# Conditional processing of the last two expert tiles, a revised end-of-kernel wait, and an earlier start for part of the expert weight splitting

A Trainium2 kernel in raw Bass, reviewed for correctness before it was run.

## The reference

~~~python
import numpy as np
import jax
import jax.numpy as jnp
def _softmax(x, axis=-1):
    return jax.nn.softmax(x, axis=axis)
def _gelu(x):
    return jax.nn.gelu(x, approximate=True)
def _silu(x):
    return jax.nn.silu(x)
def _sigmoid(x):
    return jax.nn.sigmoid(x)
def _layernorm(x, axis=-1, eps=1e-05):
    m = jnp.mean(x, axis=axis, keepdims=True)
    v = jnp.var(x, axis=axis, keepdims=True)
    return (x - m) / jnp.sqrt(v + eps)
def _scatter_add(tgt, idx, src, axis=0):
    return tgt.at[idx].add(src)
def _segment_sum(src, seg, n):
    return jax.ops.segment_sum(src, seg, n)
kernel_name = 'mk_adaln_ffn_d1_seqx_r4_41576d'
def setup_inputs(seed: int=0):
    np.random.seed(seed)
    _w = jnp.asarray
    def _rec_inputs():
        import jax
        import jax.numpy as jnp
        _rk = jax.random.key(seed)
        x = -7.109e-05 + 0.9999 * jax.random.normal(jax.random.fold_in(_rk, 1), (2, 1024, 256), jnp.float32)
        _lenS = 1024 - jax.random.randint(jax.random.fold_in(_rk, 7), (2,), 0, max(1, 1024 // 4) + 1, jnp.int32)
        _lenS2 = 1024 - jax.random.randint(jax.random.fold_in(_rk, 8), (2,), 0, max(1, 1024 // 4) + 1, jnp.int32)
        cond_1024 = -0.00356592 + 0.997978 * jax.random.normal(jax.random.fold_in(_rk, 11), (2, 256), jnp.float32)
        return (x, cond_1024)
    x, cond_1024 = _rec_inputs()
    def _L0_cond_setup():
        import jax, jax.numpy as jnp
        import numpy as np
        N, T, D, H = (128, 128, 256, 256)
        key = jax.random.key(seed)
        k1, k2, k3, k4 = jax.random.split(key, 4)
        x = jax.random.normal(k1, (N, T, D), dtype=jnp.float32)
        h0 = jax.random.normal(k2, (N, H), dtype=jnp.float32)
        Wx = jax.random.normal(k3, (D, H), dtype=jnp.float32) / np.sqrt(D)
        Wh = jax.random.normal(k4, (H, H), dtype=jnp.float32) / np.sqrt(H)
        b = jnp.zeros((H,), dtype=jnp.float32)
        return {'x': x, 'h0': h0, 'Wx': Wx, 'Wh': Wh, 'b': b}
    _L0_cond_all = _L0_cond_setup()
    _L0_cond_in = {k: v for k, v in _L0_cond_all.items() if k in ('Wx', 'Wh', 'b')}
    del _L0_cond_all
    def _L0_ffn_setup():
        import jax, jax.numpy as jnp
        import numpy as np
        D_MODEL = 256
        N_EXPERTS = 8
        TOP_K = 2
        HIDDEN = 4 * D_MODEL
        key = jax.random.key(seed)
        ks = jax.random.split(key, 6)
        B, S = (2, 512)
        x = jax.random.normal(ks[0], (B, S, D_MODEL), dtype=jnp.float32)
        shared_w1 = jax.random.normal(ks[1], (HIDDEN, D_MODEL), dtype=jnp.float32) * 0.02
        shared_w2 = jax.random.normal(ks[2], (D_MODEL, HIDDEN), dtype=jnp.float32) * 0.02
        experts_w1 = jax.random.normal(ks[3], (N_EXPERTS, HIDDEN, D_MODEL), dtype=jnp.float32) * 0.02
        experts_w2 = jax.random.normal(ks[4], (N_EXPERTS, D_MODEL, HIDDEN), dtype=jnp.float32) * 0.02
        gate_w = jax.random.normal(ks[5], (N_EXPERTS, D_MODEL), dtype=jnp.float32) * 0.02
        return {'x': x, 'shared_w1': shared_w1, 'shared_w2': shared_w2, 'experts_w1': experts_w1, 'experts_w2': experts_w2, 'gate_w': gate_w}
    _L0_ffn_all = _L0_ffn_setup()
    _L0_ffn_in = {k: v for k, v in _L0_ffn_all.items() if k in ('shared_w1', 'shared_w2', 'experts_w1', 'experts_w2', 'gate_w')}
    del _L0_ffn_all
    return {'x': x, 'cond_1024': cond_1024, 'L0_cond_Wx': _L0_cond_in['Wx'], 'L0_cond_Wh': _L0_cond_in['Wh'], 'L0_cond_b': _L0_cond_in['b'], 'L0_ffn_shared_w1': _L0_ffn_in['shared_w1'], 'L0_ffn_shared_w2': _L0_ffn_in['shared_w2'], 'L0_ffn_experts_w1': _L0_ffn_in['experts_w1'], 'L0_ffn_experts_w2': _L0_ffn_in['experts_w2'], 'L0_ffn_gate_w': _L0_ffn_in['gate_w']}
def reference(x, cond_1024, L0_cond_Wx, L0_cond_Wh, L0_cond_b, L0_ffn_shared_w1, L0_ffn_shared_w2, L0_ffn_experts_w1, L0_ffn_experts_w2, L0_ffn_gate_w):
    import jax
    import jax.numpy as jnp
    def _L0_cond_ref(x, h0, Wx, Wh, b):
        import jax, jax.numpy as jnp
        import numpy as np
        N, T, D, H = (128, 128, 256, 256)
        xp = jnp.einsum('ntd,dh->nth', x, Wx) + b
        def step(prev_h, xp_t):
            next_h = jnp.tanh(xp_t + prev_h @ Wh)
            return (next_h, next_h)
        _, h = jax.lax.scan(step, h0, jnp.swapaxes(xp, 0, 1))
        return jnp.swapaxes(h, 0, 1)
    def _L0_ffn_ref(x, shared_w1, shared_w2, experts_w1, experts_w2, gate_w):
        import jax, jax.numpy as jnp
        import numpy as np
        D_MODEL = 256
        N_EXPERTS = 8
        TOP_K = 2
        HIDDEN = 4 * D_MODEL
        B, S, D = x.shape
        T = B * S
        x_flat = x.reshape(T, D)
        shared = jnp.einsum('td,dh->th', x_flat, shared_w1.T)
        shared = jnp.einsum('th,hd->td', jax.nn.silu(shared), shared_w2.T)
        gate_logits = x_flat @ gate_w.T
        top_k_gates, top_k_idx = jax.lax.top_k(gate_logits, TOP_K)
        top_k_gates = jax.nn.softmax(top_k_gates, axis=1)
        gates = jnp.zeros((T, N_EXPERTS), dtype=x.dtype)
        gates = gates.at[jnp.arange(T)[:, None], top_k_idx].set(top_k_gates)
        h = jnp.einsum('td,ehd->teh', x_flat, experts_w1)
        expert_out = jnp.einsum('teh,edh->ted', jax.nn.silu(h), experts_w2)
        selected = jnp.einsum('ted,te->td', expert_out, gates)
        return (shared + selected).reshape(B, S, D)
    x = x + _L0_ffn_ref(_L0_cond_ref(x, cond_1024, L0_cond_Wx, L0_cond_Wh, L0_cond_b), L0_ffn_shared_w1, L0_ffn_shared_w2, L0_ffn_experts_w1, L0_ffn_experts_w2, L0_ffn_gate_w)
    return x
_drawn_inputs = setup_inputs
def setup_inputs(seed=0):
    import zlib
    import numpy as np
    out = dict(_drawn_inputs(seed))
    spreads = {'L0_cond_b': (0.0, 0.395)}
    factors = {'cond_1024': 8.0}
    for name, (base, spread) in spreads.items():
        noise = np.random.default_rng([zlib.crc32(name.encode()), seed]).standard_normal(out[name].shape)
        drawn = base * np.exp(spread * noise) if base else spread * noise
        out[name] = jnp.asarray(drawn.astype(out[name].dtype))
    for name, factor in factors.items():
        out[name] = (out[name] * factor).astype(out[name].dtype)
    return out
~~~

## The kernel before

This version passed the check below.

Parts that the change does not touch are left out, as marked.

~~~python
from contextlib import ExitStack
import numpy as np
import concourse.bass as bass
from concourse import mybir
F32 = mybir.dt.float32
F16 = mybir.dt.float16
BF16 = mybir.dt.bfloat16
U32 = mybir.dt.uint32
ALU = mybir.AluOpType
ACT = mybir.ActivationFunctionType
AX = mybir.AxisListType
P = 128
B, T, D = 2, 1024, 256
HID = 1024
E = 8
SHARED = 0
TOP = 2
K = D // P
Q = HID // P
NTOK = B * T
C = P // B
L = T // C
COLS = C * B
SPECULATIVE_ROUNDS = 3
TOLERANCE = 2.0 ** -18
EXPECTED_SAME = P * K * (COLS - B)
TILES = NTOK // P
SLOT_TILES = (TOP * NTOK + E * (P - 1)) // P
ALL_TILES = TILES + SLOT_TILES
ROW = D + 2
BANK = 512
HALVES = HID // BANK
TPB = BANK // P
WCOLS = K * HID + Q * D
MATRIX = WCOLS // 2
CHUNK = BANK
CHUNKS = WCOLS // CHUNK
FFNS = E + 1
EXPONENT = 14
STATE_SCALE = float(2 ** EXPONENT)
LEAST_MAX = 2.0 ** -40
EXPONENT_MASK = 0x7F800000
SCALE_BITS = float((EXPONENT + 2 * 127) << 23)
UP_UNSCALE = 2.0 ** (-2 * EXPONENT)
HIDDEN_SCALE = 1.0 / D
DOWN_UNSCALE = D * 2.0 ** (-2 * EXPONENT)
RING = 4
SORT_FROM = RING
SORT_TILES = TILES // 2
BOUND_BATCHES = ((0, 3), (3, 6), (6, 9))
def build(nc, x_cols, x_rows, h0_cols, wx, wh, bias, weights, gate_cols, out):
    ctx = ExitStack()
    with ctx:
        def sb(name, shape, dt=F32):
            return ctx.enter_context(nc.sbuf_tensor(name, shape, dt))
        def sem(name):
            return ctx.enter_context(nc.semaphore(name))
        sorted_rows = nc.dram_tensor("sorted_rows", [SLOT_TILES * P, ROW], F32).ap()
        w_slots = sb("w_slots", [P, FFNS * CHUNKS + 1, CHUNK])
        w_split = w_slots[:].rearrange("p s c -> p (s c)").bitcast(F16)
        bound = sb("bound", [P, FFNS, 2])
        bound_all = sb("bound_all", [P, FFNS, 2])
        w_pow = sb("w_pow", [P, FFNS, 2])
        w_scale = sb("w_scale", [P, FFNS, 2])
        ffn_scales = sb("ffn_scales", [P, 3, FFNS])
        tile_scales = sb("tile_scales", [P, ALL_TILES, 3])
        states = sb("states", [P, K, L + 1, COLS])
# ... lines 68 to 141 left out
        Z = [[ctx.enter_context(nc.psum_tensor(f"z{p}{m}", [P, BANK], F32)) for m in range(K)] for p in range(2)]
        TR = [ctx.enter_context(nc.psum_tensor(f"tr{h}", [P, BANK], F32)) for h in range(HALVES)]
        PY = ctx.enter_context(nc.psum_tensor("py", [P, BANK], F32))
        PX = ctx.enter_context(nc.psum_tensor("px", [P, BANK], F32))
# ... lines 146 to 177 left out
        GENERAL_ROUNDS = C - SPECULATIVE_ROUNDS
# ... lines 179 to 184 left out
        def _(sp):
            sp.dma_start(wx_sb, wx).then_inc(wx_in, 16)
            for n in range(NTOK // BANK):
                sp.dma_start(xT[:, :, n * BANK:(n + 1) * BANK], x_cols[n]).then_inc(x_in[n], 16)
                if n == 0:
                    sp.dma_start(bias_sb[:], bias).then_inc(bias_in, 16)
            sp.dma_start(wh_sb, wh).then_inc(wh_in, 16)
            sp.dma_start(states[:, :, 0, 0:B], h0_cols).then_inc(h0_in, 16)
            sp.dma_start(gate_sb[:], gate_cols).then_inc(gate_in, 16)
            for f in range(FFNS):
                sp.dma_start(w_slots[:, f * CHUNKS + 1:(f + 1) * CHUNKS + 1].rearrange("p s c -> p (s c)"),
                             weights[f]).then_inc(w_in[f], 16)
            sp.wait_ge(pad_ok, 3)
            sp.dma_start(sorted_rows.rearrange("(t p) r -> p t r", p=P),
                         pad_row[:].unsqueeze(1).broadcast_to([P, SLOT_TILES, ROW])).then_inc(padded, 16)
            sp.dma_start(out[NTOK:NTOK + P, :], pad_row[:, 0:D]).then_inc(padded_out, 16)
            sp.wait_ge(recurrence_over, 1)
            x_tiles = x_rows.rearrange("(t p) d -> t p d", p=P)
            out_tiles = out.rearrange("(t p) d -> t p d", p=P)
            def tile_of(dram, t):
                return dram[bass.ds(t, 1), :, :].rearrange("a p d -> (a p) d")
            for g in range(2):
                sp.dma_start(x_res[:, g], x_tiles[g]).then_inc(x_res_in[g], 16)
            def store(g, u, more):
                sp.wait_ge(summed, g + 1)
                sp.dma_start(tile_of(out_tiles, g), ys[:, u]).then_inc(stored[u], 16)
                if more:
                    sp.dma_start(x_res[:, u % 2], tile_of(x_tiles, g + 2)).then_inc(x_res_in[u % 2], 16)
            with sp.Fori(0, TILES // RING - 1) as i:
                for u in range(RING):
                    store(i * RING + u, u, True)
            sorted_tiles = sorted_rows.rearrange("(t p) r -> t p r", p=P)
            def load(t, u, refill):
                if refill:
                    sp.wait_ge(xs_mm, t - RING + 1)
                    sp.sem_inc(sp_waited, 1)
                    sp.wait_ge(idx_ok, t - RING + 1)
                sp.dma_start(xs[:, u], tile_of(sorted_tiles, t)).then_inc(xs_in[u], 16)
            sp.wait_ge(tiles_ok, 1)
            for u in range(RING):
                sp.wait_ge(sorted_ok[u], 16 * TOP * TILES // RING)
            for t in range(RING):
                load(t, t, False)
            for u in range(RING):
                store(TILES - RING + u, u, u < RING - 2)
            with sp.Fori(1, SLOT_TILES // RING) as i:
                for u in range(RING):
                    load(i * RING + u, u, True)
            for t in range(SLOT_TILES // RING * RING, SLOT_TILES):
                load(t, t % RING, True)
            sp.wait_ge(added, 16 * SLOT_TILES)
        @block.gpsimd
        def _(pool):
            nc.gpsimd.memset(identity[:], 0.0).then_inc(identity_ok, 1)
            nc.gpsimd.memset(before[:], 1.0).then_inc(identity_ok, 1)
            nc.gpsimd.memset(pad_row[:], 0.0).then_inc(pad_ok, 1)
            nc.gpsimd.memset(ones[:], 1.0).then_inc(consts, 1)
            pool.wait_ge(identity_ok, 2)
            nc.gpsimd.affine_select(out=identity[:], in_=identity[:], compare_op=ALU.not_equal, fill=1.0,
                                    base=0, pattern=[[-1, P]], channel_multiplier=1).then_inc(identity_ok, 1)
            nc.gpsimd.affine_select(out=before[:], in_=before[:], compare_op=ALU.is_gt, fill=0.0,
                                    base=0, pattern=[[1, P]], channel_multiplier=-1).then_inc(consts, 1)
            for to, pattern, start, per_partition in (
                    (iota_e[:], [[1, E]], 0, 0), (iota_full[:], [[P, TILES]], 0, 0),
                    (iota_tile[:], [[1, SLOT_TILES]], 0, 0), (token_no[:], [[P, TILES]], 0, 1)):
                nc.gpsimd.iota(to, pattern=pattern, base=start, channel_multiplier=per_partition,
                               allow_small_or_imprecise_dtypes=True).then_inc(consts, 1)
            pool.wait_ge(pad_ok, 1)
            nc.gpsimd.iota(pad_row[:, D:D + 1], pattern=[[1, 1]], base=NTOK, channel_multiplier=1,
                           allow_small_or_imprecise_dtypes=True).then_inc(pad_ok, 2)
            def waited(semaphore, value):
                pool.wait_ge(semaphore, value)
                pool.sem_inc(pool_waited, 1)
            def reduce_bounds(n, ready):
                start, end = BOUND_BATCHES[n]
                pool.wait_ge(bound_ok[n], ready)
                nc.gpsimd.partition_all_reduce(bound_all[:, start:end].rearrange("p f m -> p (f m)"),
                                               bound[:, start:end].rearrange("p f m -> p (f m)"),
                                               P, bass.bass_isa.ReduceOp.max).then_inc(bound_all_ok, 1)
            reduce_bounds(0, 1)
            reduce_bounds(1, 1)
            pool.wait_ge(routed, 1)
            def sort(t, u):
                waited(row_ok, t + 1)
                nc.gpsimd.tensor_copy(hr[:, u, :, D:ROW], meta[:, bass.ds(t, 1)].rearrange("p a k c -> p (a k) c")).then_inc(row_copied, 1)
                nc.gpsimd.tensor_copy(slot_idx[:, u], slots_u[:, bass.ds(t, 1)].rearrange("p a k -> p (a k)")).then_inc(row_copied, 1)
                waited(row_copied, t * 2 + 2)
                for k in range(TOP):
                    nc.gpsimd.indirect_dma_start(
                        out=sorted_rows, out_offset=bass.IndirectOffsetOnAxis(slot_idx[:, u, k:k + 1], 0),
                        in_=hr[:, u, k], in_offset=None).then_inc(sorted_ok[u], 16)
            pool.wait_ge(padded, 16)
            for t in range(RING):
                sort(t, t)
            reduce_bounds(2, 2 * (BOUND_BATCHES[2][1] - BOUND_BATCHES[2][0]))
            with pool.Fori(1, TILES // RING) as i:
                for u in range(RING):
                    waited(sorted_ok[u], i * (16 * TOP))
                    sort(i * RING + u, u)
            def add(t, u):
                waited(idx_ok, t + 1)
                waited(y_ok, t + (TILES + 1))
                nc.gpsimd.indirect_dma_start(
                    out=out, out_offset=bass.IndirectOffsetOnAxis(token_idx[:, u:u + 1], 0),
                    in_=ys[:, u], in_offset=None, compute_op=ALU.add).then_inc(added, 16)
                waited(added, t * 16 + 16)
            pool.wait_ge(padded_out, 16)
            for u in range(RING):
                pool.wait_ge(stored[u], 16 * TILES // RING)
            with pool.Fori(0, SLOT_TILES // RING) as i:
                for u in range(RING):
                    add(i * RING + u, u)
            for t in range(SLOT_TILES // RING * RING, SLOT_TILES):
                add(t, t % RING)
        @block.vector
        def _(dve):
            links = [0]
            def link(instruction):
                links[0] += 1
                instruction.then_inc(chain, 1)
                dve.wait_ge(chain, links[0])
            nc.vector.memset(states[:, :, 0, B:COLS], 0.0).then_inc(start_ok, 1)
            def next_start(h, count, started):
                for k in range(K):
                    dve.wait_ge(h[k], count)
                nc.vector.tensor_copy(states[:, :, 0, B:COLS], states[:, :, L, 0:COLS - B]).then_inc(started, 1)
            def find_largest(f):
                dve.wait_ge(w_in[f], 16)
                raw = w_slots[:, f * CHUNKS + 1:(f + 1) * CHUNKS + 1].rearrange("p (m s) c -> p m (s c)", m=2)
                return nc.vector.tensor_reduce(bound[:, f], raw, AX.X, ALU.max, apply_absolute_value=True)
            def find_scales(n):
                start, end = BOUND_BATCHES[n]
                dve.wait_ge(bound_all_ok, n + 1)
                flat = lambda v: v[:, start:end].rearrange("p f m -> p (f m)")
                link(nc.vector.tensor_scalar_max(flat(bound), flat(bound_all), LEAST_MAX))
                link(nc.vector.tensor_scalar(flat(w_pow).bitcast(U32), flat(bound).bitcast(U32),
                                             EXPONENT_MASK, None, ALU.bitwise_and))
                link(nc.vector.tensor_scalar(flat(w_scale).bitcast(U32), flat(w_pow).bitcast(U32),
                                             -1.0, SCALE_BITS, ALU.mult, ALU.add))
                nc.vector.tensor_scalar_mul(ffn_scales[:, 0, start:end], w_pow[:, start:end, 0], UP_UNSCALE)
                nc.vector.tensor_scalar_mul(ffn_scales[:, 1, start:end], w_scale[:, start:end, 0], HIDDEN_SCALE)
                link(nc.vector.scalar_tensor_tensor(ffn_scales[:, 2, start:end], w_pow[:, start:end, 0],
                                                    DOWN_UNSCALE, w_pow[:, start:end, 1], ALU.mult, ALU.mult))
            def split(c):
                f, m = c // CHUNKS, c % CHUNKS // (CHUNKS // 2)
                high, low = (w_split[:, (2 * c + part) * CHUNK:(2 * c + part + 1) * CHUNK] for part in range(2))
                scale = w_scale[:, f, m:m + 1]
                if c:
                    dve.wait_ge(split_ok, c)
                link(nc.vector.tensor_scalar(high, w_slots[:, c + 1], scale, None, ALU.mult))
                nc.vector.scalar_tensor_tensor(low, w_slots[:, c + 1], scale, high, ALU.mult, ALU.subtract).then_inc(split_ok, 1)
            for f in range(0, 3):
                last = find_largest(f)
            last.then_inc(bound_ok[0], 1)
            find_scales(0)
            link(nc.vector.tensor_copy(tile_scales[:, 0:TILES].rearrange("p t s -> p s t"),
                                       ffn_scales[:, :, 0:1].broadcast_to([P, 3, TILES])))
            for c in range(0, CHUNKS):
                split(c)
            next_start(h_ok, L, start_ok)
            for f in range(3, 6):
                last = find_largest(f)
            last.then_inc(bound_ok[1], 1)
            for c in range(CHUNKS, 2 * CHUNKS):
                split(c)
            next_start(h_ok, 2 * L, start_ok)
            find_scales(1)
            for c in range(2 * CHUNKS, 4 * CHUNKS):
                split(c)
            for k in range(K):
                dve.wait_ge(h_ok[k], SPECULATIVE_ROUNDS * L)
            link(nc.vector.tensor_sub(drift, states[:, :, L, 0:COLS - B], states[:, :, 0, B:COLS]))
            link(nc.vector.tensor_mul(drift_ok, drift, drift))
            link(nc.vector.tensor_scalar(drift, drift_ok, TOLERANCE ** 2, None, ALU.is_le))
            nc.vector.tensor_reduce(same_count[:], drift, AX.XY, ALU.add).then_inc(drift_counted, 1)
            dve.wait_ge(drift_summed, 1)
            nc.vector.tensor_copy(same_count_u[:], PY[:, 0:1]).then_inc(drift_known, 1)
            dve.wait_ge(drift_known, 1)
            same = dve.value_load(same_count_u[0:1, 0:1], min_val=0, max_val=EXPECTED_SAME)
            with dve.If(same != EXPECTED_SAME):
                next_start(h_ok, SPECULATIVE_ROUNDS * L, start_ok_general)
                with dve.Fori(1, GENERAL_ROUNDS) as r:
                    next_start(h_ok_general, r * L, start_ok_general)
            dve.engine_nop()
            def states_low(g, source, p):
                dve.wait_ge(x_hi_ok, g + 1)
                nc.vector.scalar_tensor_tensor(x_lo[:, p], source, STATE_SCALE, x_hi[:, p],
                                               ALU.mult, ALU.subtract).then_inc(x_lo_ok, 1)
            def shared_states(g):
                return states[:, :, bass.ds(g + 1, 1), :].rearrange("p k a n -> p k (a n)")
            def hidden_low(g):
                for h in range(HALVES):
                    dve.wait_ge(h_hi_ok, g * HALVES + (h + 1))
                    part = slice(h * TPB, (h + 1) * TPB)
                    nc.vector.scalar_tensor_tensor(
# ... lines 380 to 382 left out
            def residual(g):
                u = g % RING
                dve.wait_ge(x_res_in[u % 2], 16 * (g // 2 + 1))
                dve.wait_ge(y_ok, g + 1)
                nc.vector.tensor_add(ys[:, u], ys[:, u], x_res[:, u % 2]).then_inc(summed, 1)
            def index(t, u, n, again):
                dve.wait_ge(xs_in[u], n)
                if again:
                    dve.wait_ge(added, (t - RING + 1) * 16)
                nc.vector.tensor_copy(token_idx[:, u:u + 1], xs[:, u, D:D + 1])
                nc.vector.tensor_mul(y_scale[:, u:u + 1], xs[:, u, D + 1:D + 2],
                                     tile_scales[:, bass.ds(t + TILES, 1), 2:3].rearrange("p a n -> p (a n)")).then_inc(idx_ok, 1)
            def route_gap():
                dve.wait_ge(logits_mm, 1)
                link(nc.vector.tensor_copy(logits, PX[:, 0:TILES * E].rearrange("p (t e) -> p t e", e=E)))
                for t in range(TILES):
# ... lines 399 to 401 left out
            def route_choice():
# ... lines 403 to 407 left out
                link(last)
                dve.wait_ge(consts, 6)
                for k in range(TOP):
                    last = nc.vector.tensor_tensor(
# ... lines 412 to 417 left out
            def route_gates():
                dve.wait_ge(exp_ok, 1)
                link(nc.vector.tensor_scalar_add(denom, exp_gap, 1.0))
                link(nc.vector.reciprocal(meta[:, :, 0, 1], denom))
# ... lines 422 to 424 left out
            def route_slots():
                dve.wait_ge(prefix_mm, 1)
                nc.vector.tensor_copy(earlier, PX[:, P:2 * P].rearrange("p (t e) -> p e t", e=E))
                prefix = nc.vector.tensor_copy(per_tile, PX[:, 2 * P:3 * P].rearrange("p (t e) -> p e t", e=E))
                prefix.then_inc(prefix_read, 1)
                dve.wait_ge(prefix_read, 1)
                flat = lambda v: v.rearrange("p e t -> p (e t)")
                link(nc.vector.tensor_tensor_scan(flat(running), flat(restart), flat(per_tile), 0.0, ALU.mult, ALU.add))
                link(nc.vector.tensor_tensor(filled, running[:, :, TILES - 1:TILES].broadcast_to([P, E, TILES]),
                                             iota_full[:].unsqueeze(1).broadcast_to([P, E, TILES]), ALU.is_gt))
                link(nc.vector.tensor_reduce(tiles_of, filled, AX.X, ALU.add))
                link(nc.vector.tensor_tensor_scan(tiles_upto, ones[:, 0:E], tiles_of, 0.0, ALU.mult, ALU.add))
                nc.vector.tensor_copy(used_u, tiles_upto[:, E - 1:E])
                nc.vector.tensor_tensor(ended, tiles_upto.unsqueeze(1).broadcast_to([P, SLOT_TILES, E]),
                                        iota_tile[:].unsqueeze(2).broadcast_to([P, SLOT_TILES, E]), ALU.is_le)
                link(nc.vector.tensor_sub(base, tiles_upto, tiles_of))
                link(nc.vector.tensor_scalar_mul(tiles_upto, base, float(P)))
# ... lines 442 to 446 left out
                link(last)
                link(nc.vector.tensor_reduce(slots.rearrange("p k t -> p (k t)"), masked, AX.X, ALU.add))
                for k in range(TOP):
                    last = nc.vector.tensor_copy(slots_u[:, :, k], slots[:, k])
                last.then_inc(routed, 1)
            def route_tiles():
                link(nc.vector.tensor_reduce(expert_of, ended, AX.X, ALU.add))
                link(nc.vector.tensor_scalar_min(expert_of, expert_of, float(E - 1)))
                nc.vector.tensor_scalar_add(expert_u, expert_of, 1.0)
                link(nc.vector.tensor_tensor(is_expert, expert_of.unsqueeze(2).broadcast_to([P, SLOT_TILES, E]),
                                             iota_e[:].unsqueeze(1).broadcast_to([P, SLOT_TILES, E]), ALU.is_equal))
                for n in range(3):
                    link(nc.vector.tensor_mul(scale_parts, is_expert,
                                              ffn_scales[:, n, 1:FFNS].unsqueeze(1).broadcast_to([P, SLOT_TILES, E])))
                    last = nc.vector.tensor_reduce(tile_scales[:, TILES:ALL_TILES, n], scale_parts, AX.X, ALU.add)
                    if n < 2:
                        link(last)
                last.then_inc(tiles_ok, 1)
            for g in range(2):
                states_low(g, shared_states(g), g)
            split_done = [4 * CHUNKS]
            def split_upto(end):
                for c in range(split_done[0], end):
                    split(c)
                split_done[0] = end
            route_gap()
            route_choice()
            for g in range(TILES):
                hidden_low(g)
                if g + 2 < TILES:
                    states_low(g + 2, shared_states(g + 2), g % 2)
                else:
                    states_low(g + 2, PX[:, 0:D].rearrange("p (k n) -> p k n", k=K), g % 2)
                if g >= 1:
                    residual(g - 1)
                if g == 0:
                    route_gates()
                elif g == 1:
                    route_slots()
                elif g == 6:
                    find_scales(2)
                    route_tiles()
                elif g < TILES - 1:
                    done = g - 2 if g < 6 else g - 3
                    split_upto(4 * CHUNKS + -(-(FFNS - 4) * CHUNKS * (done + 1) // (TILES - 4)))
            residual(TILES - 1)
            index(0, 0, 16, False)
            def expert(t, u, n, again, fetch=True, index_next=True):
                hidden_low(t + TILES)
                if fetch:
                    states_low(t + (TILES + 2), PX[:, 0:D].rearrange("p (k n) -> p k n", k=K), u % 2)
                if index_next:
                    index(t + 1, (u + 1) % RING, n, again)
            for t in range(RING):
                expert(t, t, 16 * ((t + 1) // RING + 1), t + 1 >= RING)
            with dve.Fori(1, SLOT_TILES // RING) as i:
                for u in range(RING):
                    expert(i * RING + u, u, i * 16 + 16 * ((u + 1) // RING + 1), True)
            for t in range(SLOT_TILES // RING * RING, SLOT_TILES):
                expert(t, t % RING, 16 * ((t + 1) // RING + 1), True, fetch=t + 2 < SLOT_TILES, index_next=t + 1 < SLOT_TILES)
        @block.scalar
        def _(act):
            act.wait_ge(bias_in, 16)
            for n in range(NTOK // BANK):
                for m in range(K):
                    act.wait_ge(xproj_mm, n * K + m + 1)
                    nc.scalar.activation(xproj[:, m, n * BANK:(n + 1) * BANK], Z[n % 2][m][:], ACT.Identity,
                                         bias=bias_sb[:, m:m + 1]).then_inc(xproj_ok, 1)
            def steps(z, h, r):
                with act.Fori(0, L // 2) as i:
                    for u in range(2):
                        for m in range(K):
                            act.wait_ge(z[m], i * 2 + (r * L + u + 1))
                            nc.scalar.activation(column(m, i * 2 + u + 1), Z[u][m][:, 0:COLS], ACT.Tanh).then_inc(h[m], 1)
            for r in range(SPECULATIVE_ROUNDS):
# ... lines 522 to 524 left out
            act.wait_ge(drift_known, 1)
            same = act.value_load(same_count_u[0:1, 0:1], min_val=0, max_val=EXPECTED_SAME)
            with act.If(same != EXPECTED_SAME):
                with act.Fori(0, GENERAL_ROUNDS) as r:
                    steps(z_mm_general, h_ok_general, r)
                for k in range(K):
# ... lines 531 to 546 left out
            def tile_scale(g, n):
                return tile_scales[:, bass.ds(g, 1), n:n + 1].rearrange("p a n -> p (a n)")
            def silu(g, p):
                for h in range(HALVES):
                    act.wait_ge(up_mm, g * HALVES + (h + 1))
# ... lines 552 to 556 left out
            def transposed(g):
                for h in range(HALVES):
# ... lines 559 to 562 left out
                    nc.scalar.mul(hT_hi[:, h * TPB:(h + 1) * TPB].rearrange("p q n -> p (q n)"), TR[h][:],
                                  tile_scale(g, 1)).then_inc(h_hi_ok, 1)
            def sorted_in(t, p):
                act.wait_ge(xs_mm, t + 1)
                nc.scalar.mul(x_hi[:, p].rearrange("p k n -> p (k n)"), PX[:, 0:D], STATE_SCALE).then_inc(x_hi_ok, 1)
            def free_ys(g, u, stores, adds):
                if stores is not None:
                    act.wait_ge(stored[u], stores)
                if adds is not None:
                    act.wait_ge(added, adds)
            def iteration(g, u, phase, silu_next=True, sort=None, fetch="shared", stores=None, adds=None, find=None):
                def sort_row(v):
                    t, s, again = sort
# ... lines 576 to 578 left out
                    nc.scalar.copy(hr[:, s + v, :, 0:D],
                                   PX[:, 0:D].unsqueeze(1).broadcast_to([P, TOP, D])).then_inc(row_ok, 1)
                if sort is not None:
                    sort_row(0)
# ... lines 583 to 588 left out
                elif fetch == "sorted":
                    act.wait_ge(up_mm, (g + 1) * HALVES)
                    sorted_in(g + (2 - TILES), u % 2)
                if sort is not None:
                    sort_row(1)
                if find is not None:
                    find_bound(find)
                act.wait_ge(down_mm, g + 1)
                free_ys(g, u, stores, adds)
                if phase == "shared":
                    nc.scalar.mul(ys[:, u], PY[:, 0:D], tile_scale(g, 2)).then_inc(y_ok, 1)
                else:
                    act.wait_ge(idx_ok, g - (TILES - 1))
                    nc.scalar.mul(ys[:, u], PY[:, 0:D], y_scale[:, u:u + 1]).then_inc(y_ok, 1)
            act.wait_ge(split_ok, 1)
            silu(0, 0)
            for g in range(RING):
                iteration(g, g, "shared", find=g)
            for g in range(SORT_FROM, SORT_FROM + SORT_TILES):
                t = 2 * (g - SORT_FROM)
                u = g % RING
                iteration(g, u, "shared", sort=(t, t % RING, None if t < RING else 16 * TOP * (t // RING)),
                          stores=16 * (g // RING), find=g if g < 2 * (BOUND_BATCHES[2][1] - BOUND_BATCHES[2][0]) else None)
            act.wait_ge(tiles_ok, 1)
            for g in range(SORT_FROM + SORT_TILES, TILES):
                u = g % RING
                iteration(g, u, "shared", fetch="shared" if g + 2 < TILES else "sorted", stores=16 * (g // RING))
            for u in range(RING):
                iteration(TILES + u, u, "sorted", fetch="sorted", stores=16 * (TILES // RING))
            with act.Fori(1, SLOT_TILES // RING) as i:
                for u in range(RING):
                    iteration(i * RING + (TILES + u), u, "sorted", fetch="sorted", adds=i * (16 * RING) + 16 * (u + 1 - RING))
            for t in range(SLOT_TILES // RING * RING, SLOT_TILES):
                iteration(TILES + t, t % RING, "sorted", silu_next=t + 1 < SLOT_TILES,
                          fetch="sorted" if t + 2 < SLOT_TILES else None, adds=16 * (t - RING + 1))
        @block.tensor
        def _(pe):
            pe.wait_ge(wx_in, 16)
            for n in range(NTOK // BANK):
                pe.wait_ge(x_in[n], 16)
                for m in range(K):
                    if n >= 2:
                        pe.wait_ge(xproj_ok, (n - 2) * K + m + 1)
                    for k in range(K):
                        last = nc.tensor.matmul(Z[n % 2][m][:], wx_sb[:, k, m * P:(m + 1) * P],
                                                xT[:, k, n * BANK:(n + 1) * BANK], start=k == 0, stop=k == K - 1)
                    last.then_inc(xproj_mm, 1)
            pe.wait_ge(identity_ok, 3)
            pe.wait_ge(wh_in, 16)
            pe.wait_ge(h0_in, 16)
            pe.wait_ge(xproj_ok, K * NTOK // BANK)
            def inject(p, j):
                for m in range(K):
                    nc.tensor.matmul(Z[p][m][:, 0:COLS], identity[:], xproj[:, m, bass.ds(j * COLS, COLS)],
                                     start=True, stop=False)
            def router(start, end):
                for t in range(start, end):
                    for k in range(K):
                        last = nc.tensor.matmul(PX[:, t * E:(t + 1) * E], states[:, k, t + 1], gate_sb[:, k],
                                                start=k == 0, stop=k == K - 1)
                return last
            def pair(z, h, r, i, first, final, route=False):
                for u in range(2):
                    for k in range(K):
# ... lines 653 to 678 left out
            pe.wait_ge(consts, 6)
            nc.tensor.matmul(PY[:, 0:1], ones[:], same_count[:], start=True, stop=True).then_inc(drift_summed, 1)
            pe.wait_ge(drift_known, 1)
            same = pe.value_load(same_count_u[0:1, 0:1], min_val=0, max_val=EXPECTED_SAME)
# ... lines 683 to 692 left out
            pe.sem_inc(recurrence_over, 1)
            def up(g, p, f, first=False):
                pe.wait_ge(x_hi_ok, g + 1)
                pe.wait_ge(x_lo_ok, g + 1)
                if not first:
                    pe.wait_ge(hidden_ok, (g - 1) * HALVES)
                for h in range(HALVES):
# ... lines 700 to 704 left out
                    last.then_inc(up_mm, 1)
            def turn(g, first=False):
                for h in range(HALVES):
                    pe.wait_ge(hidden_ok, g * HALVES + (h + 1))
# ... lines 709 to 713 left out
                    last.then_inc(tr_mm, 1)
            def down(g, f, first=False):
                if not first:
                    pe.wait_ge(y_ok, g)
# ... lines 718 to 725 left out
                last.then_inc(down_mm, 1)
            def sorted_columns(t, u, n):
                pe.wait_ge(xs_in[u], n)
                pe.wait_ge(x_lo_ok, t + TILES)
                for k in range(K):
                    last = nc.tensor.transpose(PX[:, k * P:(k + 1) * P], xs[:, u, k * P:(k + 1) * P], identity[:])
                last.then_inc(xs_mm, 1)
            def rows(t):
# ... lines 734 to 737 left out
                last.then_inc(row_mm, 1)
            pe.wait_ge(split_ok, CHUNKS)
            up(0, 0, SHARED, first=True)
            turn(0, first=True)
# ... lines 742 to 753 left out
            for g in range(SORT_FROM, SORT_FROM + SORT_TILES):
                rows(2 * (g - SORT_FROM))
                turn(g)
                up(g + 1, (g + 1) % 2, SHARED)
                rows(2 * (g - SORT_FROM) + 1)
                down(g, SHARED)
            pe.wait_ge(tiles_ok, 1)
            pe.wait_ge(row_ok, TILES)
            def expert(t):
                return pe.value_load(expert_u[0:1, bass.ds(t, 1)], min_val=1, max_val=E)
            for g in range(SORT_FROM + SORT_TILES, TILES - 2):
                turn(g)
                up(g + 1, (g + 1) % 2, SHARED)
                down(g, SHARED)
            turn(TILES - 2)
            up(TILES - 1, 1, SHARED)
            sorted_columns(0, 0, 16)
            down(TILES - 2, SHARED)
            turn(TILES - 1)
            pe.wait_ge(split_ok, FFNS * CHUNKS)
            up(TILES, 0, expert(0))
            sorted_columns(1, 1, 16)
            down(TILES - 1, SHARED)
            def iteration(t, u, n_in, up_next=True, fetch=True):
                turn(TILES + t)
                if up_next:
                    up(TILES + t + 1, (u + 1) % 2, expert(t + 1))
                if fetch:
                    sorted_columns(t + 2, (u + 2) % RING, n_in)
                down(TILES + t, expert(t))
            with pe.Fori(0, SLOT_TILES // RING) as i:
                for u in range(RING):
                    iteration(i * RING + u, u, i * 16 + 16 * (1 + (u + 2) // RING))
            for t in range(SLOT_TILES // RING * RING, SLOT_TILES):
                iteration(t, t % RING, 16 * ((t + 2) // RING + 1), up_next=t + 1 < SLOT_TILES, fetch=t + 2 < SLOT_TILES)
def kernel(**inputs):
    import numpy as _np
    import concourse.bacc as _bacc
    from concourse import mybir as _mybir
    from concourse.bass_utils import run_bass_kernel_spmd as _run
    a = {n: _np.asarray(v) for n, v in inputs.items()}
    x = a["x"].reshape(B, C, L, D)
    w1 = _np.concatenate([a["L0_ffn_shared_w1"][None], a["L0_ffn_experts_w1"]])
    w2 = _np.concatenate([a["L0_ffn_shared_w2"][None], a["L0_ffn_experts_w2"]])
    w1 = w1.reshape(E + 1, HID, K, P).transpose(0, 3, 2, 1).reshape(E + 1, P, K * HID)
    w2 = w2.reshape(E + 1, D, Q, P).transpose(0, 3, 2, 1).reshape(E + 1, P, Q * D)
    laid = {
        "x_cols": x.transpose(3, 2, 1, 0).reshape(K, P, NTOK // BANK, BANK).transpose(2, 1, 0, 3),
        "x_rows": x.transpose(2, 1, 0, 3).reshape(NTOK, D),
        "h0_cols": a["cond_1024"].reshape(B, K, P).transpose(2, 1, 0),
# ... lines 804 to 808 left out
    }
    nc = _bacc.Bacc("TRN2", target_bir_lowering=False, num_devices=1)
    arrays, args = {}, []
    for name, v in laid.items():
        arrays[name] = _np.ascontiguousarray(v)
        args.append(nc.dram_tensor(name, v.shape, _mybir.dt.from_np(v.dtype), kind="ExternalInput").ap())
    rows = NTOK + P
    args.append(nc.dram_tensor("out", (rows, D), F32, kind="ExternalOutput").ap())
# ... lines 817 to 821 left out
~~~

## The change

The expert phase is sized for the worst case of 39 slot tiles, but routing rarely fills more than 37. The change runs tiles 0 to 36 always and puts tiles 37 and 38 behind a runtime test of the routed tile count `used_u` on Pool, DVE, ACT and PE, so the usual run skips two tiles of FFN work. SP now ends by waiting for its own last loads, because Pool already waits for each scatter-add. Four more weight chunks are split during the recurrence, and the rest are spread evenly over the shared-FFN iterations.

~~~diff
--- before.py
+++ after.py
@@ -25,8 +25,9 @@
 TOLERANCE = 2.0 ** -18
 EXPECTED_SAME = P * K * (COLS - B)
 TILES = NTOK // P
 SLOT_TILES = (TOP * NTOK + E * (P - 1)) // P
+COMMON_TILES = SLOT_TILES // 4 * 4 + 1
 ALL_TILES = TILES + SLOT_TILES
 ROW = D + 2
 BANK = 512
 HALVES = HID // BANK
@@ -46,8 +47,9 @@
 DOWN_UNSCALE = D * 2.0 ** (-2 * EXPONENT)
 RING = 4
 SORT_FROM = RING
 SORT_TILES = TILES // 2
+EARLY_CHUNKS = 4 * CHUNKS + 4
 BOUND_BATCHES = ((0, 3), (3, 6), (6, 9))
 def build(nc, x_cols, x_rows, h0_cols, wx, wh, bias, weights, gate_cols, out):
     ctx = ExitStack()
     with ctx:
@@ -231,9 +233,10 @@
                 for u in range(RING):
                     load(i * RING + u, u, True)
             for t in range(SLOT_TILES // RING * RING, SLOT_TILES):
                 load(t, t % RING, True)
-            sp.wait_ge(added, 16 * SLOT_TILES)
+            for t in range(COMMON_TILES, SLOT_TILES):
+                sp.wait_ge(xs_in[t % RING], 16 * (t // RING + 1))
         @block.gpsimd
         def _(pool):
             nc.gpsimd.memset(identity[:], 0.0).then_inc(identity_ok, 1)
             nc.gpsimd.memset(before[:], 1.0).then_inc(identity_ok, 1)
@@ -280,8 +283,10 @@
             with pool.Fori(1, TILES // RING) as i:
                 for u in range(RING):
                     waited(sorted_ok[u], i * (16 * TOP))
                     sort(i * RING + u, u)
+            pool.wait_ge(tiles_ok, 1)
+            used = pool.value_load(used_u[0:1, 0:1], min_val=1, max_val=SLOT_TILES)
             def add(t, u):
                 waited(idx_ok, t + 1)
                 waited(y_ok, t + (TILES + 1))
                 nc.gpsimd.indirect_dma_start(
@@ -293,10 +298,13 @@
                 pool.wait_ge(stored[u], 16 * TILES // RING)
             with pool.Fori(0, SLOT_TILES // RING) as i:
                 for u in range(RING):
                     add(i * RING + u, u)
-            for t in range(SLOT_TILES // RING * RING, SLOT_TILES):
+            for t in range(SLOT_TILES // RING * RING, COMMON_TILES):
                 add(t, t % RING)
+            with pool.If(used > COMMON_TILES):
+                for t in range(COMMON_TILES, SLOT_TILES):
+                    add(t, t % RING)
         @block.vector
         def _(dve):
             links = [0]
             def link(instruction):
@@ -348,9 +356,9 @@
             for c in range(CHUNKS, 2 * CHUNKS):
                 split(c)
             next_start(h_ok, 2 * L, start_ok)
             find_scales(1)
-            for c in range(2 * CHUNKS, 4 * CHUNKS):
+            for c in range(2 * CHUNKS, EARLY_CHUNKS):
                 split(c)
             for k in range(K):
                 dve.wait_ge(h_ok[k], SPECULATIVE_ROUNDS * L)
             link(nc.vector.tensor_sub(drift, states[:, :, L, 0:COLS - B], states[:, :, 0, B:COLS]))
@@ -463,9 +471,9 @@
                         link(last)
                 last.then_inc(tiles_ok, 1)
             for g in range(2):
                 states_low(g, shared_states(g), g)
-            split_done = [4 * CHUNKS]
+            split_done = [EARLY_CHUNKS]
             def split_upto(end):
                 for c in range(split_done[0], end):
                     split(c)
                 split_done[0] = end
@@ -487,9 +495,9 @@
                     find_scales(2)
                     route_tiles()
                 elif g < TILES - 1:
                     done = g - 2 if g < 6 else g - 3
-                    split_upto(4 * CHUNKS + -(-(FFNS - 4) * CHUNKS * (done + 1) // (TILES - 4)))
+                    split_upto(EARLY_CHUNKS + -(-(FFNS * CHUNKS - EARLY_CHUNKS) * (done + 1) // (TILES - 4)))
             residual(TILES - 1)
             index(0, 0, 16, False)
             def expert(t, u, n, again, fetch=True, index_next=True):
                 hidden_low(t + TILES)
@@ -501,10 +509,17 @@
                 expert(t, t, 16 * ((t + 1) // RING + 1), t + 1 >= RING)
             with dve.Fori(1, SLOT_TILES // RING) as i:
                 for u in range(RING):
                     expert(i * RING + u, u, i * 16 + 16 * ((u + 1) // RING + 1), True)
-            for t in range(SLOT_TILES // RING * RING, SLOT_TILES):
-                expert(t, t % RING, 16 * ((t + 1) // RING + 1), True, fetch=t + 2 < SLOT_TILES, index_next=t + 1 < SLOT_TILES)
+            for t in range(SLOT_TILES // RING * RING, COMMON_TILES):
+                expert(t, t % RING, 16 * ((t + 1) // RING + 1), True, fetch=False, index_next=t + 1 < COMMON_TILES)
+            used = dve.value_load(used_u[0:1, 0:1], min_val=1, max_val=SLOT_TILES)
+            with dve.If(used > COMMON_TILES):
+                t = COMMON_TILES
+                index(t, t % RING, 16 * (t // RING + 1), True)
+                states_low(t + 1 + TILES, PX[:, 0:D].rearrange("p (k n) -> p k n", k=K), (t + 1) % 2)
+                for t in range(COMMON_TILES, SLOT_TILES):
+                    expert(t, t % RING, 16 * ((t + 1) // RING + 1), True, fetch=False, index_next=t + 1 < SLOT_TILES)
         @block.scalar
         def _(act):
             act.wait_ge(bias_in, 16)
             for n in range(NTOK // BANK):
@@ -617,11 +632,18 @@
                 iteration(TILES + u, u, "sorted", fetch="sorted", stores=16 * (TILES // RING))
             with act.Fori(1, SLOT_TILES // RING) as i:
                 for u in range(RING):
                     iteration(i * RING + (TILES + u), u, "sorted", fetch="sorted", adds=i * (16 * RING) + 16 * (u + 1 - RING))
-            for t in range(SLOT_TILES // RING * RING, SLOT_TILES):
-                iteration(TILES + t, t % RING, "sorted", silu_next=t + 1 < SLOT_TILES,
-                          fetch="sorted" if t + 2 < SLOT_TILES else None, adds=16 * (t - RING + 1))
+            def last_iteration(t, end):
+                iteration(TILES + t, t % RING, "sorted", silu_next=t + 1 < end, fetch=None, adds=16 * (t - RING + 1))
+            for t in range(SLOT_TILES // RING * RING, COMMON_TILES):
+                last_iteration(t, COMMON_TILES)
+            used = act.value_load(used_u[0:1, 0:1], min_val=1, max_val=SLOT_TILES)
+            with act.If(used > COMMON_TILES):
+                sorted_in(COMMON_TILES + 1, (COMMON_TILES + 1) % 2)
+                silu(TILES + COMMON_TILES, COMMON_TILES % 2)
+                for t in range(COMMON_TILES, SLOT_TILES):
+                    last_iteration(t, SLOT_TILES)
         @block.tensor
         def _(pe):
             pe.wait_ge(wx_in, 16)
             for n in range(NTOK // BANK):
@@ -783,10 +805,17 @@
                 down(TILES + t, expert(t))
             with pe.Fori(0, SLOT_TILES // RING) as i:
                 for u in range(RING):
                     iteration(i * RING + u, u, i * 16 + 16 * (1 + (u + 2) // RING))
-            for t in range(SLOT_TILES // RING * RING, SLOT_TILES):
-                iteration(t, t % RING, 16 * ((t + 2) // RING + 1), up_next=t + 1 < SLOT_TILES, fetch=t + 2 < SLOT_TILES)
+            for t in range(SLOT_TILES // RING * RING, COMMON_TILES):
+                iteration(t, t % RING, 0, up_next=t + 1 < COMMON_TILES, fetch=False)
+            used = pe.value_load(used_u[0:1, 0:1], min_val=1, max_val=SLOT_TILES)
+            with pe.If(used > COMMON_TILES):
+                t = COMMON_TILES
+                up(TILES + t, t % 2, expert(t))
+                sorted_columns(t + 1, (t + 1) % RING, 16 * ((t + 1) // RING + 1))
+                for t in range(COMMON_TILES, SLOT_TILES):
+                    iteration(t, t % RING, 0, up_next=t + 1 < SLOT_TILES, fetch=False)
 def kernel(**inputs):
     import numpy as _np
     import concourse.bacc as _bacc
     from concourse import mybir as _mybir
~~~

## The check

The check is the build for the chip, then a run in the instruction-level simulator with its race detector on. The run must end, and the outputs must be finite and agree with the reference within bounds. The ways it can end:

A. it passes
B. a data race: two accesses to the same memory (SBUF, PSUM or DRAM) that nothing orders, a PSUM bank conflict among them
C. a semaphore race: a wait that different increments can meet, or an increment or clear that is not ordered with a wait and can change what the wait sees
D. deadlock or hang: instructions wait on each other for ever, whether the build finds the cycle, the simulator stops, or the run times out
E. NaN or inf turns up in an output or on the way
F. wrong values: finite, but they differ from the reference by more than the check allows
G. a read of memory that was never written or still holds another tile's data, or an access out of bounds
H. the build refuses the kernel: no space, an operand or instruction that the hardware rules do not allow, or a check of the builder such as low-precision accumulation
I. the chip stops the program with an error

## The review, before the run

The constants are TILES = 16, SLOT_TILES = 5112 // 128 = 39, COMMON_TILES = 37, RING = 4, CHUNKS = 8 and EARLY_CHUNKS = 36. The unrolled tail was tiles 36, 37 and 38. It is now tile 36 always, with 37 and 38 inside the `If`.

**Skipped work.** When `used <= 37`, tiles 37 and 38 hold only pad rows, whose token index is NTOK + p and whose data is zero. Skipping their add leaves the real rows of `out` unchanged. `used` lies between 32 and 39, inside `min_val=1, max_val=SLOT_TILES`.

**Visibility of `used_u`.** DVE writes it in `route_slots`, several `link` waits before `last.then_inc(tiles_ok, 1)`. ACT and PE already wait on `tiles_ok`, and Pool gains `pool.wait_ge(tiles_ok, 1)`. DVE's own load follows many chain waits. All four engines read one value, so they branch alike. Pool's new wait comes after its sort loop and after `reduce_bounds(2, ...)`, which DVE needs before `route_tiles`, so no cycle forms.

**State at the end of the loops (t = 35).**
- PE has run `sorted_columns(37)`, so xs_mm = 38.
- ACT has run `sorted_in(37, 1)`, so x_hi_ok = 54.
- DVE has run `states_low(53)` and `index(36)`, so x_lo_ok = 54 and idx_ok = 37.
- Tile 36 needs idx_ok >= 37 and y_ok >= 53 for its add. Both arrive without tile 37.

**Taken branch.**
- PE `up(53, 1)` needs x_hi_ok and x_lo_ok >= 54 and hidden_ok >= 104, all met.
- `sorted_columns(38, 2, 160)` needs xs_in[2] = 160, which is ten loads, and x_lo_ok >= 54. PX has therefore been read by ACT and DVE before it is overwritten.
- ACT `sorted_in(38, 0)` waits xs_mm >= 39. `x_hi[:, 0]` is free because `silu(52)` already waited for `up(52)`.
- ACT `silu(53, 1)` waits up_mm, which PE gives before it needs anything new from ACT.
- DVE `index(37)` needs added >= 544, that is add(33), which depends on nothing in the branch. `states_low(54)` waits x_hi_ok >= 55. `x_lo[:, 0]` was last read by `up(52)`, finished before `hidden_low(52)`.
- PE `up(54, 0)` waits x_hi_ok and x_lo_ok >= 55. `index(38)` waits added >= 560. The parities of x_hi, x_lo and Z agree on every engine.

**SP.** Loads 37 and 38 need xs_mm and idx_ok of 34 and 35, reached on both paths. The final waits are xs_in[1] >= 160 and xs_in[2] >= 160, with ten loads on each. Dropping `sp.wait_ge(added, ...)` is safe because every `add` ends in `waited(added, t * 16 + 16)`.

**Split schedule.** Chunks 32 to 35 belong to f = 4, whose scale comes from `find_scales(1)`. Afterwards the bound is 36 + 3 * (done + 1). At g = 5 it is exactly 48, one past the last chunk of f = 5, before `find_scales(2)` runs at g = 6. At g = 7 it is 51, and at g = 14 it is 72, which PE's `FFNS * CHUNKS` wait needs. Splitting chunk 47 writes slot 47 and reads slot 48. The raw f = 6 data that ACT's bound search reads starts at slot 49, so there is no overlap. The chunk order and `split_ok` counts stay sequential.

**PSUM.** TR and PY keep their producer and consumer waits. Z[1] is rewritten by `up(53)` only after `silu(51)`.

**Numerics.** No arithmetic changes; the order of adds for real tiles is the same.

**Least trusted place.** `used_u` itself: its declaration is not shown, so its dtype and any aliasing with memory reused later rest on the neighbouring `expert_u`, which is read the same way. After that comes an `If` as the last item of an engine's block. The untaken path leaves tile 37's x_hi and x_lo unused, which is harmless.

Chances: A 0.88, B 0.03, C 0.015, D 0.03, E 0.005, F 0.015, G 0.01, H 0.01, I 0.005.

Forecast: A.

## The result

The version passed the check.

## Which parts matter

Each of these was run through the same check:

- the change without its part at lines 284 to 299 (from `def add(t, u):`) of the kernel before: deadlocked ("DeadlockException: Deadlock detected! / simulate(): machine quiescent with 5 timeline(s) still parked — deadlock: /   core 0 I-529: parked on SemWait { wait: SyncWait { sync_type: semaphore, id: 175, ant_name: Some("idx_ok"), wait_mode: sem_ge_imm, wait_value: Some(38), wait_reg: None }, receive_overhead_ns: 8 }")

## Why

**Pool, DVE, ACT and PE must skip the same tiles.** COMMON_TILES is 39 // 4 * 4 + 1 = 37. Tile 36 always runs. The FFN passes and scatter-adds of tiles 37 and 38 run only if `used > COMMON_TILES`, while SP still loads both tiles. Pool, DVE, ACT and PE each load `used_u[0:1, 0:1]`. DVE writes it in `route_slots`, before `last.then_inc(tiles_ok, 1)` in `route_tiles`. PE and ACT already waited on `tiles_ok`, and Pool gained `pool.wait_ge(tiles_ok, 1)`. All four therefore test one settled value.

**The run that settles this.** The change was run without its Pool part, and it deadlocked on `idx_ok` with `wait_value: Some(38)`. DVE comes first in the count. It issues `index(0, 0, 16, False)`, then `index(t + 1, ...)` for t = 0 to 35, which makes 37 increments. At t = 36, `index_next=t + 1 < COMMON_TILES` is false, so `idx_ok` stops at 37. The 38th increment is `index(37)`, inside `with dve.If(used > COMMON_TILES)`.

On Pool, the old tail loop runs `add(36)`, which needs `idx_ok` at 37 and gets it. Next comes `add(37)`, whose `waited(idx_ok, t + 1)` needs 38. The waiter is Pool at `add(37)`, and the holder is DVE's `index(37)`, which was skipped. ACT also has a wait for 38, but inside its own `If`, where DVE would supply the increment. The four other parked waits are not printed.

**What that run also implies.** Had the routing used more than 37 tiles, DVE would have issued `index(37)`. Its waits, `xs_in[1]` at 160 and `added` at 544, could be met. The checked inputs therefore appear to take the skipped path.

**Skipped adds lose nothing.** A tile at or beyond `used` holds only pad rows. Their data is zero, and their token numbers start at NTOK, outside the real rows.

**SP's last wait had to change.** The old `sp.wait_ge(added, 16 * SLOT_TILES)` asks for 624. With 37 adds the count ends at 592, so keeping the line would park SP for ever (not run). Pool covers completion itself with `waited(added, t * 16 + 16)`. SP now waits for `xs_in[1]` and `xs_in[2]` at 160, and each receives ten loads. On the skipped path nobody else waits for the load of tile 38.

**The earlier splits have no spare chunk.** After EARLY_CHUNKS = 36, `split_upto` reaches 36 + 3 * (done + 1). At g = 5 that is 48, an exclusive end, so the last chunk split is 47, the last of f = 5. `find_scales(2)` fills the scales of f = 6 to 8 only at g = 6. With `4 * CHUNKS + 5` the bound at g = 5 would be 37 + 12 = 49. Chunk 48 would then read `w_scale` for f = 6 before it was written (not run).

**The taken branch holds by counting only.** PE finishes its loop having run `sorted_columns` for tiles 0 to 37. Inside the branch it fetches tile 38 after `up` of tile 37, and `pe.wait_ge(x_lo_ok, t + TILES)` asks for 54, which has been reached. PX has by then been read for tile 37 by both ACT and DVE. ACT's `sorted_in(COMMON_TILES + 1, ...)` waits for `xs_mm` at 39. DVE's `states_low` for the same tile waits for `x_hi_ok` at 55.

**What is not settled.** No run shown demonstrates the taken branch, and no separate run removes the new SP wait or the split schedule. The declaration of `used_u` is in the lines left out. The time saved is not shown.

## On a chip

No chip run is shown, and the checked inputs appear not to enter the branch for tiles 37 and 38. On a chip, a routing with `used` of 38 or 39 would run that code. A wait there that asks for more than that path supplies would show as a hang: the Trainium skill's page "Debugging Trainium Hangs" lists semaphore waits that cannot be satisfied among the kernel-level causes.

## The review in hindsight

The forecast was right. Two steps decided it: "All four engines read one value, so they branch alike", and the end-of-loop count "idx_ok = 37" with tile 36's add needing no more than that. The run without the Pool part parks on exactly the next value, 38.

The split schedule was also worked out properly, with the bound "exactly 48" placed before `find_scales(2)`.

There are two real gaps. "Dropping `sp.wait_ge(added, ...)` is safe" is true but too weak. With 37 adds, `added` ends at 592 and the old wait asks for 624, so removing it was required. The review also traced both the taken branch and the skipped path, and did not say that one run with one `used` value exercises only one of them.

## What to carry to other kernels

When a runtime test skips the last trips of a pipeline, list every engine that waits on a count those trips raise, and recount each such wait for the skipped path. One engine left unconditional can be enough to deadlock, as the run without the Pool part shows. Look at final waits too, since a total sized for the worst case is out of reach once trips that raise it are skipped. A pass on one input covers only the branch direction that input takes; the other direction needs an input of its own, or at least a count by hand.
